# A change to a kernel

A Trainium2 kernel in raw Bass. Each change is traced through the code before it is run; then its result is given, and at the end why.

## The inputs

From the reference program:

~~~python
kernel_name = 'mk_adaln_d1_jaxref_r8_e04ca5'
~~~

The reference program's inputs, by name, type and shape:

~~~text
L0_attn_x: float32 [8, 256, 256]
L0_attn_qkv_w: float32 [768, 256]
L0_attn_proj_w: float32 [256, 256]
L0_attn_proj_b: float32 [256]
L0_ffn_gate_w: float32 [16, 256]
L0_ffn_w1: bfloat16 [16, 176, 256]
L0_ffn_w2: bfloat16 [16, 256, 176]
L0_ffn_w3: bfloat16 [16, 176, 256]
L0_ffn_sw1: bfloat16 [352, 256]
L0_ffn_sw2: bfloat16 [256, 352]
L0_ffn_sw3: bfloat16 [352, 256]
L0_c: float32 [8, 256]
L0_wmod: float32 [256, 1536]
~~~

## The kernel

This version passes the check below. Parts that the changes do not touch are left out, as marked.

~~~python
from contextlib import ExitStack
import concourse.bass as bass
import numpy as np
from concourse import mybir
F32 = mybir.dt.float32
I32 = mybir.dt.int32
BF16 = mybir.dt.bfloat16
ALU = mybir.AluOpType
ACT = mybir.ActivationFunctionType
AX = mybir.AxisListType
B, N, D = 8, 256, 256
T = B * N
P = 128
C = D // P
TT = T // P
U = N // P
HEADS, HD, WIN = 32, 8, 8
QB = 16
KB = 2 * QB
GH = 8
OC = GH * HD
G = D // OC
BL = P // QB
# ... lines 24 to 26 left out
E, I, SI, TOPK = 16, 176, 352, 2
IH = I // 2
SK = -(-SI // P)
PARTS = 3
PB = 32 * PARTS
NS = (T * TOPK + E * (P - 1)) // P
RING = 4
GT = 4
GROUPS = TT // GT
STAGE = E * SI
EXACT = 3
ROUND = (0, TT - 3 * U, TT)
ROUNDS = len(ROUND) - 1
MOST = max(z - a for a, z in zip(ROUND, ROUND[1:]))
WARM = 30
ZEROED = B
PIECE = 1024
# ... lines 44 to 53 stand in the diff
BCW = P + U * BL * QB + 2 * P
def build(nc, x, wqkvT, projT, proj_b, cT, wmod, gateT, w13T, w2T, sw13T, sw2T, cf, cb, out):
    ctx = ExitStack()
    with ctx:
        def sb(name, shape, dt=F32):
            return ctx.enter_context(nc.sbuf_tensor(name, shape, dt))
        def sem(name):
            return ctx.enter_context(nc.semaphore(name))
        class Region:
            def __init__(self, tensor):
                self.tensor, self.at = tensor, 0
            def take(self, pattern, shape, dt=F32):
                n = int(np.prod([v for v in shape])) * (2 if dt == BF16 else 4) // 4
                v = self.tensor[:, self.at:self.at + n]
                self.at += n
                assert self.at <= self.tensor.shape[1]
                if dt != F32:
                    v = v.bitcast(dt)
                if len(shape) == 1:
                    return v
                names = pattern.split()
                return v.rearrange(f"p ({pattern}) -> p {pattern}", **dict(zip(names[1:], shape[1:])))
# ... lines 76 to 80 left out
        late = Region(second_region)
        last = Region(second_region)
        xT_region = sb("xT_region", [P, C * T])
        xT = xT_region[:, :].rearrange("p (c t) -> p c t", c=C)
        early = Region(xT_region)
        early.at = C * T - 11 * D
        xs = sb("xs", [P, TT, D])
        cft = sb("cft", [P, FCW])
# ... lines 89 to 101 left out
        gbb = sb("gbb", [P, B, D])
# ... lines 103 to 110 left out
        xn = attn.take("u d", (U, D,))
        hT = attn.take("c n", (C, N,))
        region = sb("region", [P, 12288])
        at = C * GH * N
        qbd = region[:, 0:at].rearrange("p (c h n) -> p c h n", c=C, h=GH)
        kT = attn.take("c n", (C, PADN,))
        qT = attn.take("c n", (C, N,))
        vS = attn.take("u d", (U, D,))
        S = region[:, at:at + 2048].rearrange("p (u g q) -> p u g q", u=U, g=GH)
        PT = region[:, at + 2048:at + 4096].rearrange("p (u g q) -> p u g q", u=U, g=GH)
        vbd = region[:, at + 4096:at + 8192].rearrange("p (b o f) -> p b o f", o=G, f=OC)
        vbd_h = region[:, at + 4096:at + 8192].rearrange("p (b m h) -> p b m h", m=KB, h=GH)
        mx = sb("mx", [P, U, NBLK])
        rsum = attn.take("u c t", (U, C, P,))
        w13_late = region[:, 0:STAGE // 2].bitcast(BF16)
        w13 = [v.rearrange("p (e i) -> p e i", e=E) for v in (staged, w13_late)]
        yk = region[:, 0:TOPK * TT * D].rearrange("p (k t d) -> p k t d", k=TOPK, t=TT)
        w2 = sb("w2", [IH, 2, E, D])
# ... lines 129 to 137 stand in the diff
        cand = sb("cand", [P, MOST, E])
        oh = sb("oh", [P, TOPK, TT, E])
        ohb = sb("ohb", [P, TT + 1, E], BF16)
        top = sb("top", [P, TOPK, TT])
        rtop = sb("rtop", [P, TOPK, TT])
        gatew = sb("gatew", [P, TOPK, TT])
        den = sb("den", [P, TT])
        have = sb("have", [P, E])
        tiles_of = sb("tiles_of", [P, ROUNDS + 1, E])
        behind = sb("behind", [P, ROUNDS + 1, E])
# ... lines 148 to 184 stand in the diff
        addmask = cbt[:, P:P + U * BL * QB].rearrange("p (u x q) -> p u x q", u=U, q=2 * QB)
        bank = [ctx.enter_context(nc.psum_tensor(f"bank{i}", [P, 1024], F32)) for i in range(4)]
        SP = [bank[0], bank[1]]
        SPV = [SP[u][:, :].rearrange("p (x h y t) -> p x h y t", x=BL // 2, h=GH, y=2) for u in range(U)]
        ZP = [bank[2][:, u * 512:u * 512 + D].rearrange("p (c t) -> p c t", c=C) for u in range(U)]
        SM = [SP[u][:, 0:D].rearrange("p (c t) -> p c t", c=C) for u in range(U)]
        M0 = bank[3][:, 0:512]
        M1 = bank[3][:, 512:1024]
        M = [M0, M1]
        MB = [M[u][:, 0:C * P].rearrange("p (c t) -> p c t", c=C) for u in range(U)]
        LG = M1[:, C * P:C * P + U * E].rearrange("p (u e) -> p u e", u=U)
        def pair(n):
            return bank[(n + (n >= SK * AHEAD)) % 2]
        def SA(n):
            return pair(n)[:, 0:GT * P]
        def SB(n):
            return pair(n)[:, 512:512 + GT * P]
        def UP(s):
            return bank[0][:, (s % 2) * 512:(s % 2) * 512 + 2 * I]
        def RTP(s):
            return bank[1][:, (s % 2) * 512:(s % 2) * 512 + C * P]
        def HT(s):
            return bank[2][0:IH, (s % 2) * 512:(s % 2) * 512 + 2 * P].rearrange("p (k t) -> p k t", t=P)
# ... lines 208 to 217 stand in the diff
            "st", "mv", "ve", "rs", "xn", "mu", "h"))
        xT_p, xT_s, lg_p, lg_s = (sem(n) for n in ("xT_p", "xT_s", "lg_p", "lg_s"))
        ld_g, ld_sw, ld_ew, ld_late = (sem(n) for n in ("ld_g", "ld_sw", "ld_ew", "ld_late"))
        su_p, su_s, su_m, sy_p, sy_s, sh_s = (sem("s" + n) for n in ("u_p", "u_s", "u_m", "y_p", "y_s", "h_s"))
        rt, ohb_s, rank_p, rank_s, pos_s, gate_s, row_w = (sem(n) for n in (
            "rt", "ohb_s", "rank_p", "rank_s", "pos_s", "gate_s", "row_w"))
# ... lines 224 to 230 stand in the diff
        hi_s, less_s, mid_s, lo_s = (sem("part_" + n) for n in ("hi", "less", "mid", "lo"))
        fetch = [sem(f"fetch{k}") for k in range(RING)]
        put = [sem(f"put{k}") for k in range(RING)]
        ld_y = [sem(f"ld_y{k}") for k in range(B)]
        f_a, f_b, f_c, f_d, f_e = (sem("f_" + n) for n in "abcde")
        ld_c, ld_cf, ld_qkv, ld_cb, ld_wp = (sem("ld_" + n) for n in ("c", "cf", "qkv", "cb", "wp"))
        warm_s = sem("warm_s")
        ld_x = [sem(f"ld_x{k}") for k in range(B)]
        ld_wm = [sem(f"ld_wm{k}") for k in range(3)]
        mod_c = sem("mod_c")
        c_exp, c_den, c_inv, c_silu = (sem("c_" + n) for n in ("exp", "den", "inv", "silu"))
        mod_p, mod_r, g_sgn, g_abs, g_fin, modT_p, modT_s, mod_st, mod_ld, ld_gb = (sem(n) for n in (
            "mod_p", "mod_r", "g_sgn", "g_abs", "g_fin", "modT_p", "modT_s", "mod_st", "mod_ld", "ld_gb"))
        pads, v_z, q_e, v_w, v_e, pb_s = (sem(n) for n in ("pads", "v_z", "q_e", "v_w", "v_e", "pb_s"))
        ln_st, ln_mv, ln_ve, ln_rs, ln_xn = (sem("ln_" + n) for n in ("st", "mv", "ve", "rs", "xn"))
        hT_p, hT_s, q_p, q_s, k_p, k_s, v_p, v_s = (sem(n) for n in (
            "hT_p", "hT_s", "q_p", "q_s", "k_p", "k_s", "v_p", "v_s"))
        s_p, s_m, s_t, s_mx, s_sub = (sem("s_" + n) for n in ("p", "m", "t", "mx", "sub"))
        pt_p, pt_s, sm_p, z_p, z_r, o_s, pr_p, ga_s, x1_s = (sem(n) for n in (
            "pt_p", "pt_s", "sm_p", "z_p", "z_r", "o_s", "pr_p", "ga_s", "x1_s"))
        st_out = sem("st_out")
        block = ctx.enter_context(nc.Block())
        def wait(eng, s, v):
            if not (isinstance(v, int) and v <= 0):
                eng.wait_ge(s, v)
# ... lines 256 to 260 left out
        def _(sp):
            sp.dma_start(cts[:, :, :], cT.rearrange("(c p) b -> p c b", p=P)).then_inc(ld_c, 16)
            wmod_t = wmod.rearrange("(c p) n -> p c n", p=P)
            def load_wmod(k):
                sp.dma_start(wms[:, :, k * 512:(k + 1) * 512], wmod_t[:, :, k * 512:(k + 1) * 512]).then_inc(ld_wm[k], 16)
            def load_x(b):
                sp.dma_start(xs[:, U * b:U * b + U, :], x_t[:, U * b:U * b + U, :]).then_inc(ld_x[b], 16)
# ... lines 268 to 272 left out
            sp.wait_ge(pads, 4)
            for k in range(2):
                for r in (0, WIN + N):
                    sp.dma_start(vd[k, r:r + WIN], vbd[0:WIN, 0].rearrange("p o f -> p (o f)")).then_inc(v_z, 16)
            def spread_q(b):
                wait(sp, q_s, b + 1)
                wait(sp, s_p, U * b)
                for h in range(GH // 2 if b == 0 else GH):
                    sp.dma_start(qbd[h:P:GH, :, h, :], qT[h:P:GH, :, :]).then_inc(q_e, 16)
            def values_out(b):
                wait(sp, v_s, b + 1)
                wait(sp, v_e, 16 * G * (b - 1))
                sp.dma_start(vd[b % 2, WIN:WIN + N].rearrange("(u p) d -> p u d", p=P), vS[:, :, :]).then_inc(v_w, 16)
            def values_in(b):
                wait(sp, v_w, 16 * (b + 1))
                wait(sp, z_p, U * b)
                for o in range(G):
                    rows = vd[b % 2, :, OC * o:OC * (o + 1)]
                    sp.dma_start(vbd[KB * o:KB * (o + 1), :, o, :],
                                 bass.AP(rows.tensor, rows.offset, [[D, KB], [QB * D, N // QB], [1, OC]])).then_inc(v_e, 16)
            def modulation(b):
                wait(sp, l2_h, b - 1)
                wait(sp, mod_ld, 16 * b)
                sp.dma_start(modb[:, b % 2, :], moddram[b, 2 * D:5 * D].partition_broadcast(P)).then_inc(mod_ld, 16)
            spread_q(0)
            sp.wait_ge(v_z, 16 * 4)
            values_out(0)
            sp.wait_ge(g_fin, 1)
            sp.dma_start(moddram, modrow[:, :]).then_inc(mod_st, 16)
            values_in(0)
            load_x(2)
            sp.wait_ge(mod_st, 16)
# ... lines 305 to 312 left out
                if b + 1 < B:
                    modulation(b + 1)
                    values_in(b + 1)
            sp.dma_start(gbb[:, :, :], bass.AP(moddram.tensor, moddram.offset + 5 * D,
                                               [[0, P], [6 * D, B], [1, D]])).then_inc(ld_gb, 16)
# ... lines 318 to 336 stand in the diff
                sp.dma_start(out_t[b], xs[:, U * b:U * b + U, :]).then_inc(st_out, 16)
            sp.wait_ge(st_out, 16 * B)
        @block.gpsimd
        def _(gp):
            gp.memset(pb[:, :], 0.0).then_inc(pads, 1)
            gp.memset(kT[:, :, :], 0.0).then_inc(pads, 1)
            gp.wait_ge(c_silu, 1)
            gp.memset(qbd, 0.0).then_inc(pads, 1)
# ... lines 345 to 351 stand in the diff
            gp.memset(behind[:, 0], 0.0)
            gp.memset(apart[:, 4], 0.0).then_inc(pads, 1)
            gp.wait_ge(ld_cf, 16)
            def rstd1(b):
                wait(gp, ln_ve, b + 1)
                gp.tensor_tensor(rstd[:, :], ve[:, :], nhalf, ALU.pow).then_inc(ln_rs, 1)
            def rstd2(b):
                wait(gp, l2_ve, b + 1)
                gp.tensor_tensor(rstd2s[:, :], ve2[:, :], nhalf, ALU.pow).then_inc(l2_rs, 1)
            def modulated(b):
                wait(gp, l2_xn, b + 1)
# ... lines 363 to 368 stand in the diff
                gp.tensor_tensor(hx[:, U * b:U * b + U, :], h2[:, :, :],
                                 modb[:, b % 2, D:2 * D].unsqueeze(1).to_broadcast([P, U, D]), ALU.add).then_inc(l2_h, 1)
            def place_rows(r, i):
                if i == 0:
                    gp.wait_ge(pos_s, r + 1)
# ... lines 374 to 380 stand in the diff
                if after > 1:
                    rstd1(it + 2)
                if not first:
                    modulated(it - 1)
                if after == 0:
# ... lines 386 to 392 stand in the diff
            rstd2(B - 1)
            for i in range(FIRST, TOPK * ROUND[1]):
                place_rows(0, i)
# ... lines 396 to 403 stand in the diff
                                      oob_is_err=False).then_inc(put[s % RING], 16)
            for s in range(NS):
                give(s)
        @block.scalar
        def _(act):
            act.dma_start(cft[:, :], cf).then_inc(ld_cf, 16)
# ... lines 410 to 414 left out
            act.wait_ge(pads, 1)
# ... lines 416 to 426 left out
            def keep_q(b):
                wait(act, q_p, b + 1)
                wait(act, q_e, 16 * GH * b)
                act.activation(qT[:, :, :].rearrange("p c n -> p (c n)"), M1, ACT.Copy).then_inc(q_s, 1)
            def keep_k(b):
                wait(act, k_p, b + 1)
                if b == 0:
                    act.wait_ge(pads, 2)
                wait(act, s_p, U * b)
                act.activation(kT[:, :, WIN:WIN + N], M0.rearrange("p (c n) -> p c n", c=C), ACT.Copy).then_inc(k_s, 1)
            def keep_v(b):
                wait(act, v_p, b + 1)
                wait(act, v_w, 16 * b)
                act.activation(vS[:, :, :].rearrange("p u d -> p (u d)"), M1, ACT.Copy).then_inc(v_s, 1)
            def turned_h(b):
# ... lines 442 to 444 left out
                for u in range(U):
                    t = U * b + u
                    last = act.activation(xT[:, :, t * P:(t + 1) * P], MB[u], ACT.Copy)
# ... lines 448 to 450 left out
                act.activation(score[:, U * b:U * b + U, :], LG, ACT.Exp, scale=-1.0).then_inc(lg_s, 1)
            def exponent(it, u):
                n = U * it + u
                wait(act, pt_p, n + 1)
                wait(act, z_p, n - U + 1)
# ... lines 456 to 462 stand in the diff
                n = STAGE // 2
                act.dma_start(staged[:, k * n:(k + 1) * n], w13T[:, k * n:(k + 1) * n]).then_inc(ld_ew, 16)
            def piece(i):
                if i < C:
                    act.wait_ge(ld_sw, 32)
                    last = act.activation(sw13[:, i], sw13_came[:, i], ACT.Copy)
                elif i == C:
                    last = act.activation(sw2[:, :, :].rearrange("p f d -> p (f d)"), sw2_came, ACT.Copy)
                else:
                    k, j = divmod(i - C - 1, E * D // PIECE)
                    act.wait_ge(ld_w2[k], 16)
                    at = slice(j * PIECE, (j + 1) * PIECE)
                    if k == 1:
                        act.wait_ge(wide_s, C + 1 + E * D // PIECE)
                    last = act.activation(w2[:, k].rearrange("p e d -> p (e d)")[:, at], w2_came[k][:, at], ACT.Copy)
                last.then_inc(wide_s, 1)
# ... lines 479 to 504 left out
            act.wait_ge(pads, 7)
# ... lines 506 to 511 left out
            act.wait_ge(pads, 4)
# ... lines 513 to 518 left out
            def silu_g(n):
                p = SI - (SK - 1) * P if n % SK == SK - 1 else P
                wait(act, su_p, n + 1)
                wait(act, su_m, n - 1)
                act.activation(act_g[0:p, n % 2, :], SA(n)[0:p], ACT.Silu).then_inc(su_s, 1)
            silu_g(0)
            turned_h(B - 1)
            silu_g(1)
            gate_exp(B - 1)
            silu_g(2)
            act.wait_ge(z_p, TT)
# ... lines 530 to 535 stand in the diff
                act.activation(act_s[:, s % 2, :], UP(s)[:, 0:I], ACT.Silu).then_inc(silu_s, 1)
            def high(s):
                wait(act, rT_p, s + 1)
                wait(act, up_p, s - 1)
                act.activation(parts[:, s % 2, 0], RTP(s), ACT.Copy).then_inc(hi_s, 1)
            def middle(s):
                wait(act, less_s, s + 1)
                act.activation(parts[:, s % 2, 1], rest[:, s % 2], ACT.Copy).then_inc(mid_s, 1)
            def result(s):
                wait(act, y_p, s + 1)
                wait(act, put[s % RING], 16 * (s // RING))
                act.activation(yo[:, s % RING, :], YP(s), ACT.Copy).then_inc(yo_s, 1)
# ... lines 548 to 556 left out
            for s in range(NS):
# ... lines 558 to 567 left out
            def scaled_y(b):
                act.wait_ge(ld_y[b], 16 * TOPK)
# ... lines 570 to 582 left out
        def _(dve):
            def stats(xt, k):
# ... lines 585 to 592 left out
                dve.tensor_scalar(ve[:, :], mv[:, :, 1], EPS, None, ALU.add).then_inc(ln_ve, 1)
# ... lines 594 to 606 left out
            dve.tensor_scalar(csig[:, :, :], csig[:, :, :], 1.0, None, ALU.add).then_inc(c_den, 1)
# ... lines 608 to 610 left out
            dve.tensor_tensor(cts[:, :, :], cts[:, :, :], csig[:, :, :], ALU.mult).then_inc(c_silu, 1)
            dve.wait_ge(mod_p, 1)
            dve.tensor_copy(modrow[:, 0:D], bank[0][0:B, 0:D])
            dve.tensor_scalar(modrow[:, D:2 * D], bank[0][0:B, D:2 * D], 1.0, None, ALU.add).then_inc(mod_c, 1)
# ... lines 615 to 621 left out
            dve.tensor_copy(modrow[:, 5 * D:6 * D], bank[1][0:B, D:2 * D]).then_inc(mod_r, 1)
# ... lines 623 to 637 left out
            def by_window(it, u):
# ... lines 639 to 641 left out
                dve.tensor_tensor(S[:, u].rearrange("p g (m t) -> p (g m) t", t=QB),
                                  SP[u][:, :].rearrange("p (m t) -> p m t", t=QB),
                                  window.unsqueeze(1).to_broadcast([P, BL * GH, QB]), ALU.mult).then_inc(s_m, 1)
# ... lines 645 to 650 left out
            def less_maximum(it, u):
# ... lines 652 to 654 left out
                dve.tensor_reduce(mx[:, u], sv, AX.X, ALU.max).then_inc(s_mx, 1)
                wait(dve, s_mx, n + 1)
                dve.tensor_tensor(S[:, u].rearrange("p g (k j) -> p (g k) j", j=KB), sv,
                                  mx[:, u, :].unsqueeze(2).to_broadcast([P, NBLK, KB]), ALU.subtract).then_inc(s_sub, 1)
            def over_sum(it, u):
# ... lines 660 to 665 left out
                dve.tensor_tensor(OT[:, u], ZP[u], rsum[:, u], ALU.mult).then_inc(o_s, 1)
            def residual(it, u):
# ... lines 668 to 670 left out
                dve.tensor_tensor(ao[:, u], SP[u][:, 512:512 + D], modb[:, it % 2, 0:D], ALU.mult).then_inc(ga_s, 1)
                wait(dve, ga_s, n + 1)
                dve.tensor_tensor(xs[:, n, :], xs[:, n, :], ao[:, u], ALU.add).then_inc(x1_s, 1)
            def ln2_stats(it):
# ... lines 675 to 683 left out
                dve.tensor_scalar(ve2[:, :], mv2[:, :, 1], EPS, None, ALU.add).then_inc(l2_ve, 1)
# ... lines 685 to 692 left out
            def link(ins):
                links[0] += 1
                ins.then_inc(rt, 1)
                dve.wait_ge(rt, links[0])
# ... lines 697 to 713 left out
            def chosen(r):
                a, z = ROUND[r], ROUND[r + 1]
                dve.tensor_tensor(ohb[:, a:z, :], oh[:, 0, a:z], oh[:, 1, a:z], ALU.add).then_inc(ohb_s, 1)
            def ranked(r):
# ... lines 718 to 720 left out
                link(dve.tensor_tensor(score[:, a:z], ranks[:, 0:n * E].rearrange("p (t e) -> p t e", e=E),
                                       have[:, :].unsqueeze(1).to_broadcast([P, n, E]), ALU.add))
                dve.tensor_tensor(have[:, :], have[:, :], ranks[:, n * E:(n + 1) * E], ALU.add).then_inc(rank_s, 1)
                dve.wait_ge(rank_s, r + 1)
            new, shift, diff, keep, last_shift = (apart[:, q] for q in range(5))
            def new_tiles(r):
                link(dve.tensor_scalar(cnti[:, :], have[:, :], float(P - 1), None, ALU.add))
                link(dve.tensor_scalar(cnti[:, :], cnti[:, :], P.bit_length() - 1, None, ALU.arith_shift_right))
                link(dve.tensor_copy(tiles_of[:, r + 1], cnti[:, :]))
                link(dve.tensor_tensor(new, tiles_of[:, r + 1], tiles_of[:, r], ALU.subtract))
                link(dve.tensor_tensor_scan(behind[:, r + 1], one, new, behind[:, r, E - 1:E], ALU.mult, ALU.add))
                link(dve.tensor_tensor(shift, behind[:, r + 1], tiles_of[:, r + 1], ALU.subtract))
                link(dve.tensor_tensor(diff, last_shift, shift, ALU.subtract))
            def placed(r):
                a, z = ROUND[r], ROUND[r + 1]
                n = [P, z - a, E]
                rank, near = score[:, a:z], cand[:, 0:z - a]
                link(dve.scalar_tensor_tensor(near, rank, 1.0 / P,
                                              tiles_of[:, r].unsqueeze(1).to_broadcast(n), ALU.mult, ALU.is_lt))
                link(dve.tensor_tensor(near, near, diff.unsqueeze(1).to_broadcast(n), ALU.mult))
                link(dve.tensor_tensor(near, near, shift.unsqueeze(1).to_broadcast(n), ALU.add))
# ... lines 742 to 747 stand in the diff
                link(dve.scalar_tensor_tensor(keep, new, 0.0, diff, ALU.is_gt, ALU.mult))
                link(dve.tensor_tensor(last_shift, last_shift, keep, ALU.subtract))
            def main(it, first, after):
                if after == 0:
                    ranked(0)
# ... lines 753 to 778 left out
                if after:
                    by_window(it + 1, 0)
                    turn_s(it + 1, 0)
                residual(it, 1)
            def modulated(b):
# ... lines 784 to 789 stand in the diff
                dve.tensor_tensor(hx[:, U * b:U * b + U, :], h2[:, :, :],
                                  modb[:, b % 2, D:2 * D].unsqueeze(1).to_broadcast([P, U, D]), ALU.add).then_inc(l2_h, 1)
            dve.wait_ge(ld_pb, 16 * PARTS)
            dve.tensor_copy(pb3[:, :], pb[:, :]).then_inc(pb_s, 1)
            for k in range(1, PARTS):
                dve.wait_ge(pb_s, 2 * k - 1)
                for q in range(k, PARTS):
                    a = slice(32 * q, 32 * q + 32)
# ... lines 798 to 800 left out
                for q in range(k, PARTS):
                    a = slice(32 * q, 32 * q + 32)
                    last = dve.tensor_copy(pb3[a, :], pb[a, :])
                last.then_inc(pb_s, 1)
            by_window(0, 0)
            turn_s(0, 0)
            over(main)
# ... lines 808 to 887 stand in the diff
                wait(dve, lo_s, s - 1)
                dve.tensor_tensor(rest[:, s % 2], RTP(s), parts[:, s % 2, 0], ALU.subtract).then_inc(less_s, 1)
            def low(s):
                wait(dve, mid_s, s + 1)
                dve.tensor_tensor(parts[:, s % 2, 2], rest[:, s % 2], parts[:, s % 2, 1], ALU.subtract).then_inc(lo_s, 1)
            def hidden(s):
                wait(dve, silu_s, s + 1)
                wait(dve, ht_p, s - 1)
                dve.tensor_tensor(hid[:, s % 2, :], act_s[:, s % 2, :], UP(s)[:, I:2 * I], ALU.mult).then_inc(hid_s, 1)
            def turned_hidden(s):
                wait(dve, ht_p, s + 1)
                wait(dve, y_p, s - 1)
                dve.tensor_copy(hT2[0:IH, s % 2], HT(s)).then_inc(ht_s, 1)
            less_high(0)
            less_high(1)
            low(0)
            low(1)
            less_high(2)
            hidden(0)
# ... lines 907 to 912 stand in the diff
                    low(s + 3)
                if s + 2 < NS:
# ... lines 915 to 920 stand in the diff
                    k = U * b + u
                    last = dve.scalar_tensor_tensor(yk[:, 0, k], yk[:, 1, k], gatew[:, 1, k:k + 1], yk[:, 0, k],
                                                    ALU.mult, ALU.add)
                last.then_inc(f_b, 1)
            def with_shared(t):
                dve.wait_ge(f_b, t // U + 1)
                dve.wait_ge(sy_p, t + 1)
                dve.tensor_tensor(yk[:, 0, t], YP(t), yk[:, 0, t], ALU.add).then_inc(sy_s, 1)
# ... lines 929 to 935 stand in the diff
                dve.wait_ge(f_c, b + 1)
                dve.wait_ge(sh_s, min(U * b + U, GT * AHEAD))
                v = xs[:, U * b:U * b + U, :]
                dve.tensor_tensor(v, v, yk[:, 0, U * b:U * b + U, :], ALU.add).then_inc(f_d, 1)
            times_b(6)
            times_b(7)
            times_b(8)
            for k in range(RING):
                dve.wait_ge(put[k], 16 * len(range(k, NS, RING)))
            times_b(9)
            combine(0)
            times_b(10)
            combine(1)
            modulated_y(0)
            times_b(11)
# ... lines 951 to 980 left out
        def _(pe):
# ... lines 982 to 1104 left out
            def up_shared(n):
                g, f = divmod(n, SK)
                p = SI - (SK - 1) * P if f == SK - 1 else P
                wait(pe, su_m, n - 1)
# ... lines 1109 to 1112 left out
                last.then_inc(su_p, 1)
            def count(r):
                pe.wait_ge(ohb_s, r + 1)
                pe.wait_ge(k_s, B)
                a, z = ROUND[r], ROUND[r + 1]
                n = z - a
                pe.matmul(ranks[:, 0:n * E], before, ohb[:, a:z, :].rearrange("p t e -> p (t e)"),
                          start=True, stop=False, skip_group_check=True)
                for t in range(n):
                    last = pe.matmul(ranks[:, (t + 1) * E:(n + 1) * E].rearrange("p (t e) -> p t e", e=E), onesb,
                                     ohb[:, a + t, :].unsqueeze(1).to_broadcast([P, n - t, E]), start=False,
                                     stop=t == n - 1, skip_group_check=True)
                last.then_inc(rank_p, 1)
            def main(it, first, after):
# ... lines 1127 to 1146 left out
                if not after:
                    pe.wait_ge(wide_s, C + 1)
                    pe.wait_ge(ga_s, TT - 1)
# ... lines 1150 to 1157 left out
            make_v(0)
            pe.wait_ge(mod_r, 1)
            pe.wait_ge(ld_cb, 16)
            scores(0, 0)
            over(main)
# ... lines 1163 to 1194 stand in the diff
                for c in range(C):
                    last = pe.transpose(RTP(s)[:, c * P:(c + 1) * P], rows[:, s % RING, c * P:(c + 1) * P], ident)
                last.then_inc(rT_p, 1)
            held = [pe.alloc_register(f"expert_of_tile{k}") for k in range(RING)]
            later = [pe.alloc_register(f"expert_of_late_tile{k}") for k in range(RING)]
            experts = [None] * NS
            def load_experts(i):
                regs = (held, later)[i % 2][:NS - RING * i]
                pe.reg_load(regs, expert[0:1, 1 + RING * i:1 + RING * i + len(regs)])
                experts[RING * i:RING * i + len(regs)] = [pe.snap(r, min_val=0, max_val=E - 1) for r in regs]
# ... lines 1205 to 1212 left out
            def turn_hidden(s):
                wait(pe, hid_s, s + 1)
                wait(pe, ht_s, s - 1)
                for k in range(2):
                    last = pe.transpose(HT(s)[:, k, :], hid[:, s % 2, k * IH:(k + 1) * IH], ident)
                last.then_inc(ht_p, 1)
            def down(s):
                wait(pe, ht_s, s + 1)
                wait(pe, yo_s, s - 1)
                for k in range(2):
                    last = pe.matmul(YP(s), hT2[0:IH, s % 2, k, :], w2[:, k, bass.ds(experts[s], 1), :],
                                     start=k == 0, stop=k == 1)
                last.then_inc(y_p, 1)
            pe.wait_ge(su_m, SK * AHEAD)
            pe.wait_ge(ld_ew, 32)
            pe.wait_ge(ld_late, 16)
            pe.wait_ge(wide_s, 11)
            pe.wait_ge(exp_s, 1)
# ... lines 1231 to 1237 left out
            for s in range(NS):
                turn_hidden(s)
                if s == NS - 1:
                    up_shared(SK * AHEAD)
                if s + 2 < NS:
                    if (s + 2) % RING == 0:
                        load_experts((s + 2) // RING)
                    up(s + 2)
# ... lines 1246 to 1252 stand in the diff
            pe.wait_ge(yo_s, NS)
            for g in range(AHEAD, GROUPS):
                down_shared(g)
_OUT = (B, N, D)
def kernel(**inputs):
    import numpy as np
# ... lines 1259 to 1261 left out
    a = {k: np.asarray(v) for k, v in inputs.items()}
    row = np.arange(P)
    t, j = np.arange(QB), np.arange(KB)
    d = j[:, None] - WIN - t[None, :]
    inside = (d >= -WIN) & (d < WIN)
    m = np.where(inside, (WIN - np.abs(d) / 2.0) / WIN * HD ** -0.5, 1.0)
    cf = np.zeros((P, FCW), np.float32)
    cf[:, slice(*FC["ident"])] = np.eye(P)
    cf[:, slice(*FC["window"])] = np.tile(m, (G, 1))
# ... lines 1271 to 1280 stand in the diff
    cb[:, BCW - 2 * P:BCW - P] = row[:, None] < row[None, :]
    cb[:, BCW - P:] = 1.0
    key = QB * np.arange(U * BL)[:, None] + j[None, :] - WIN
    ok = inside[:, None, :] & ((key >= 0) & (key < N)).T[:, :, None]
    cb[:, P:P + U * BL * QB] = np.tile(np.where(ok, 0.0, -1e30).reshape(KB, -1), (G, 1))
    cb = cb.astype(ml_dtypes.bfloat16)
    o, e, h = np.meshgrid(np.arange(G), np.arange(HD), np.arange(GH), indexing="ij")
    head_first = ((o * GH + h) * HD + e).ravel()
    j, e, w = np.meshgrid(np.arange(G), np.arange(HD), np.arange(GH), indexing="ij")
    by_four = ((w * G + j) * HD + e).ravel()
    w, j, e = np.meshgrid(np.arange(GH), np.arange(G), np.arange(HD), indexing="ij")
    head_last = ((w * G + j) * HD + e).ravel()
    wqkv = a["L0_attn_qkv_w"]
    wqkvT = np.concatenate([wqkv[k * D + order] for k, order in enumerate((head_first, head_first, by_four))], axis=0).T
    w13 = np.concatenate([a["L0_ffn_w1"], a["L0_ffn_w3"]], axis=1)
    sw13 = np.concatenate([a["L0_ffn_sw1"], a["L0_ffn_sw3"]], axis=0)
    sw2 = np.zeros((SK * P, D), a["L0_ffn_sw2"].dtype)
    sw2[:SI] = a["L0_ffn_sw2"].T
    arrays = {
        "gateT": a["L0_ffn_gate_w"].T,
        "w13T": w13.reshape(E, 2 * I, C, P).transpose(3, 2, 0, 1).reshape(P, -1),
        "w2T": a["L0_ffn_w2"].reshape(E, D, 2, IH).transpose(3, 2, 0, 1),
# ... lines 1303 to 1321 left out
~~~

## The check

Each version is built for the chip and then run in the instruction-level simulator with its race detector on. The run must end, and the outputs must be finite and agree with the reference within bounds. A version can fail by a data race, a semaphore race, a deadlock, NaN or inf, wrong values, a read of memory that it has not written, or a refusal by the build. The simulator fills memory that was never written with NaN and refuses most reads of bytes that still belong to an earlier tile. The race detector takes semaphore waits and drains, with what follows from them, as order. Queue order serves between TensorE's matmuls and transposes, except in the row-tile case below; on another engine it does not order a compute instruction's write after an earlier compute instruction's read, whatever the distance. It also counts as data races, when nothing orders them, two engines on one PSUM bank and 32-partition quadrant, reads included; two matmuls from different row tiles of one tiling mode into one bank and quadrant; and two Pool instructions in which different Q7 cores both read or both write the same 16 partitions, the cores being counted from each operand's start partition. A wait on an engine's compute instruction covers its earlier compute instructions. Most reads of SBUF or PSUM bytes last written under another tensor's name are refused, padding included.

## Change 1, to the kernel above

~~~diff
--- before.py
+++ after.py
@@ -44,10 +44,10 @@
 PIECES = ((), (0, 1), (2, 3), (4, 5), (6, 7), (8, 9), (10,), ())
 AHEAD = 2
 NONE = 8192
+RW = D + 2
 FC = {}
 _w = 0
-for _n, _k in (("ident", P), ("window", QB), ("octets", KB), ("nhalf", 2), ("rev", E), ("lane", P), ("tile", NS),
-               ("turn", TOPK * TT), ("row1", 1), ("one", E)):
+for _n, _k in (("ident", P), ("window", QB), ("octets", KB), ("nhalf", 2), ("rev", E), ("row", 1), ("token", TT), ("one", E)):
     FC[_n] = (_w, _w + _k)
     _w += _k
 FCW = _w
@@ -129,9 +129,10 @@
         OT = attn.take("u c t", (U, C, P,))
         ao = attn.take("u d", (U, D,))
         h2 = sb("h2", [P, U, D])
-        hx = sb("hx", [P, TT, D])
+        hxw = sb("hxw", [P, TT, RW])
+        hx = hxw[:, :, 0:D]
         gws = sb("gws", [P, C, E])
-        zeros = sb("zeros", [P, D])
+        zeros = sb("zeros", [P, RW])
         sw13 = sb("sw13", [P, C, 2 * SI])
         sw2 = sb("sw2", [P, SK, D])
         score = sb("score", [P, TT, E])
@@ -148,37 +149,35 @@
         apart = sb("apart", [P, 5, E])
         cnti = sb("cnti", [P, E], I32)
         pos = sb("pos", [P, TOPK * TT])
-        posi = sb("posi", [P, 3, TOPK * TT], I32)
-        posf = sb("posf", [P, 2, TOPK * TT])
+        posi = sb("posi", [P, 1, TOPK * TT], I32)
         act_g = late.take("j t", (2, GT * P,))
         hid_g = late.take("j f t", (2, SK, GT * P,))
-        yg = late.take("j d", (2, D,))
-        lane_oh = [xT[:, k, 0:T // 2].bitcast(BF16).rearrange("p (t l) -> p t l", l=P) for k in range(TOPK)]
-        tile_oh = late.take("k s", (TOPK * TT, NS,), BF16)
-        val = late.take("k v s", (TOPK * TT, 2, NS,), BF16)
-        owner = late.take("s e", (NS, E,))
-        slot = sb("slot", [P, 4, NS])
+        kept = region[:, TOPK * TT * D:TOPK * TT * D + GT * AHEAD * D].rearrange("p (t d) -> p t d", d=D)
+        owner = late.take("e", (ROUNDS * E,))
+        owners = late.take("j", (1,))
+        diagonal = late.take("s", (NS + NS % 2,), BF16)[:, 0:NS]
+        left_of = sb("left_of", [P, NS])
         sloti = sb("sloti", [P, NS], I32)
         expert = sb("expert", [P, NS + 2], I32)
-        rows = last.take("j d", (RING, D,))
+        at_rows = (TOPK * TT + GT * AHEAD) * D
+        rows = region[:, at_rows:at_rows + RING * RW].rearrange("p (j d) -> p j d", d=RW)
         parts = last.take("j m t", (2, EXACT, C * P,), BF16)
         rest = last.take("j t", (2, C * P,))
         act_s = last.take("j w", (2, I,))
         hid = last.take("j w", (2, I,))
         hT2 = last.take("j k t", (2, 2, P,))
         yo = last.take("j d", (RING, D,))
-        came = hx[:, U:].rearrange("p t d -> p (t d)").bitcast(BF16)
+        came = hxw[:, U:].rearrange("p t d -> p (t d)").bitcast(BF16)
         sw13_came = came[:, 0:C * 2 * SI].rearrange("p (c i) -> p c i", c=C)
         sw2_came = came[:, C * 2 * SI:C * 2 * SI + SK * D]
         w2_came = [w2[:, 1].rearrange("p e d -> p (e d)").bitcast(BF16)[:, 0:E * D],
-                   hx[0:IH, TT // 2:].rearrange("p t d -> p (t d)").bitcast(BF16)]
-        STAGED = {1: 3, 4: 8, 5: 9, 6: 10, 7: 11}
+                   hxw[0:IH, TT // 2:].rearrange("p t d -> p (t d)").bitcast(BF16)[:, 0:E * D]]
+        STAGED = {1: 3, 4: 9, 5: 10, 6: 11, 7: 11}
         ident = cft[:, FC["ident"][0]:FC["ident"][1]]
         window = cft[:, FC["window"][0]:FC["window"][1]]
         octets = cft[:, FC["octets"][0]:FC["octets"][1]]
         nhalf = cft[:, FC["nhalf"][0]:FC["nhalf"][1]]
-        rev, lane, tileno, turn, row1, one = (cft[:, FC[n][0]:FC[n][1]] for n in (
-            "rev", "lane", "tile", "turn", "row1", "one"))
+        rev, rowno, token, one = (cft[:, FC[n][0]:FC[n][1]] for n in ("rev", "row", "token", "one"))
         identb = cbt[:, 0:P]
         before = cbt[:, BCW - 2 * P:BCW - P]
         onesb = cbt[:, BCW - P:BCW]
@@ -208,10 +207,10 @@
         def YP(s):
             return bank[3][:, (s % 2) * 512:(s % 2) * 512 + D]
         ranks = M0[:, C * P:C * P + (MOST + 1) * E]
-        sitting = bank[2][:, 512:512 + 2 * NS]
+        owned_by = bank[2][:, 0:NS]
         vd = nc.dram_tensor("vd", [2, PADN, D], F32, kind="Internal").ap()
         moddram = nc.dram_tensor("moddram", [B, 6 * D], F32, kind="Internal").ap()
-        hslots = nc.dram_tensor("hslots", [NS * P, D], F32, kind="Internal").ap()
+        hslots = nc.dram_tensor("hslots", [NS * P, RW], F32, kind="Internal").ap()
         hslots_t = hslots.rearrange("(s p) d -> p s d", p=P)
         yrows = nc.dram_tensor("yrows", [TOPK * T, D], F32, kind="Internal").ap()
         l2_st, l2_mv, l2_ve, l2_rs, l2_xn, l2_mu, l2_h = (sem("l2_" + n) for n in (
@@ -224,7 +223,7 @@
         row_z = sem("row_z")
         wide_s = sem("wide_s")
         ld_w2 = [sem(f"ld_w2{k}") for k in range(2)]
-        val_s, slot_p, who_s, exp_s = (sem(n) for n in ("val_s", "slot_p", "who_s", "exp_s"))
+        own_s, own_p, exp_s, base_s, sya_s, to_s = (sem(n) for n in ("own_s", "own_p", "exp_s", "base_s", "sya_s", "to_s"))
         up_p, silu_s, hid_s, ht_p, ht_s, y_p = (sem("m_" + n) for n in ("up", "silu", "hid", "ht", "hts", "y"))
         ld_pb = sem("ld_pb")
         rT_p, yo_s = (sem(n) for n in ("rT_p", "yo_s"))
@@ -318,19 +317,18 @@
             def load_rows(s):
                 if s == 0:
                     sp.wait_ge(row_w, 16 * TOPK * TT)
-                if s == 0:
-                    sp.wait_ge(su_m, SK * AHEAD)
                 wait(sp, rT_p, s - RING + 1)
+                wait(sp, to_s, s - RING + 1)
                 sp.dma_start(rows[:, s % RING, :], hslots[P * s:P * s + P]).then_inc(fetch[s % RING], 16)
             for s in range(NS):
                 load_rows(s)
-            y_t = yrows.rearrange("(k b u p) d -> b p k u d", k=TOPK, u=U, p=P)
+            y_t = yrows.rearrange("(b u p k) d -> b p k u d", k=TOPK, u=U, p=P)
             sp.wait_ge(y_p, NS)
             for k in range(RING):
                 sp.wait_ge(put[k], 16 * len(range(k, NS, RING)))
             for b in range(B):
                 for k in range(TOPK):
-                    sp.dma_start(yk[:, k, U * b:U * b + U, :], y_t[b, :, k]).then_inc(ld_y[b], 16)
+                    sp.dma_start(yk[:, k, U * b:U * b + U, :], y_t[b, :, TOPK - 1 - k]).then_inc(ld_y[b], 16)
             out_t = out.rearrange("(b u p) d -> b p u d", u=U, p=P)
             for b in range(B):
                 sp.wait_ge(f_d, b + 1)
@@ -345,7 +343,9 @@
             gp.memset(vbd, 0.0).then_inc(pads, 1)
             gp.memset(ones_row[:, :], 1.0)
             gp.memset(ohb[:, :, :], 0.0).then_inc(pads, 1)
-            gp.memset(zeros[:, :], 0.0).then_inc(pads, 1)
+            gp.memset(zeros[:, 0:D], 0.0)
+            gp.memset(zeros[:, D:D + 1], float(NONE))
+            gp.memset(zeros[:, D + 1:], 0.0).then_inc(pads, 1)
             gp.memset(expert[:, :], 0)
             gp.memset(have[:, :], 0.0)
             gp.memset(tiles_of[:, 0], 0.0)
@@ -363,6 +363,7 @@
                 wait(gp, mod_ld, 16 * (b + 1))
                 if b in STAGED:
                     gp.wait_ge(wide_s, STAGED[b])
+                gp.tensor_copy(hxw[:, U * b:U * b + U, D], token[:, U * b:U * b + U])
                 gp.tensor_tensor(h2[:, :, :], h2[:, :, :],
                                  modb[:, b % 2, 2 * D:3 * D].unsqueeze(1).to_broadcast([P, U, D]), ALU.mult).then_inc(l2_mu, 1)
                 wait(gp, l2_mu, b + 1)
@@ -374,7 +375,7 @@
                 k, t = divmod(i, ROUND[r + 1] - ROUND[r])
                 t += ROUND[r]
                 gp.indirect_dma_start(hslots, bass.IndirectOffsetOnAxis(ap=posi[:, 0, k * TT + t:k * TT + t + 1], axis=0),
-                                      hx[:, t, :], None).then_inc(row_w, 16)
+                                      hxw[:, t, :], None).then_inc(row_w, 16)
             def main(it, first, after):
                 if not first:
                     rstd2(it - 1)
@@ -386,7 +387,7 @@
                     gp.wait_ge(row_z, 16 * ZEROED)
                     for i in range(FIRST):
                         place_rows(0, i)
-            FIRST = 6
+            FIRST = 4
             rstd1(0)
             rstd1(1)
             over(main)
@@ -396,8 +397,7 @@
             for i in range(TOPK * (ROUND[2] - ROUND[1])):
                 place_rows(1, i)
             def give(s):
-                if s == 0:
-                    gp.wait_ge(who_s, 2)
+                wait(gp, to_s, s + 1)
                 wait(gp, yo_s, s + 1)
                 gp.indirect_dma_start(yrows, bass.IndirectOffsetOnAxis(ap=sloti[:, s:s + 1], axis=0),
                                       yo[:, s % RING, :], None, bounds_check=TOPK * T - 1,
@@ -456,7 +456,7 @@
                 act.activation(PT[:, u].rearrange("p h q -> p (h q)"), SP[u][:, :], ACT.Exp).then_inc(pt_s, 1)
             def zero(k):
                 a, z = k * NS // ZEROED, (k + 1) * NS // ZEROED
-                act.dma_start(hslots_t[:, a:z], zeros[:, :].unsqueeze(1).to_broadcast([P, z - a, D])).then_inc(row_z, 16)
+                act.dma_start(hslots_t[:, a:z], zeros[:, :].unsqueeze(1).to_broadcast([P, z - a, RW])).then_inc(row_z, 16)
             def load_second(k):
                 act.dma_start(w2_came[k], w2T[:, k].rearrange("p e d -> p (e d)")).then_inc(ld_w2[k], 16)
             def load_first(k):
@@ -530,6 +530,9 @@
             act.dma_start(w13_late, w13T[:, STAGE:]).then_inc(ld_late, 16)
             for n in range(3, SK * AHEAD):
                 silu_g(n)
+            for t in range(GT * AHEAD):
+                wait(act, sy_p, t + 1)
+                act.activation(kept[:, t], YP(t), ACT.Copy).then_inc(sya_s, 1)
             def silu(s):
                 wait(act, up_p, s + 1)
                 wait(act, hid_s, s - 1)
@@ -742,6 +745,8 @@
                 link(dve.scalar_tensor_tensor(near, near, float(P), rank, ALU.mult, ALU.add))
                 link(dve.tensor_tensor(oh[:, :, a:z], oh[:, :, a:z],
                                        near.unsqueeze(1).to_broadcast([P, TOPK, z - a, E]), ALU.mult))
+                dve.wait_ge(wide_s, STAGED[B - 1])
+                dve.tensor_copy(hxw[:, a:z, D + 1], rtop[:, 0, a:z])
                 pos_r = pos[:, :].rearrange("p (k t) -> p k t", k=TOPK)[:, :, a:z]
                 link(dve.tensor_reduce(pos_r, oh[:, :, a:z], AX.X, ALU.add))
                 dve.tensor_copy(posi[:, 0].rearrange("p (k t) -> p k t", k=TOPK)[:, :, a:z], pos_r).then_inc(pos_s, 1)
@@ -784,6 +789,7 @@
                 dve.wait_ge(l2_xn, b + 1)
                 dve.wait_ge(mod_ld, 16 * (b + 1))
                 dve.wait_ge(wide_s, STAGED[b])
+                dve.tensor_copy(hxw[:, U * b:U * b + U, D], token[:, U * b:U * b + U])
                 dve.tensor_tensor(h2[:, :, :], h2[:, :, :],
                                   modb[:, b % 2, 2 * D:3 * D].unsqueeze(1).to_broadcast([P, U, D]), ALU.mult).then_inc(l2_mu, 1)
                 dve.wait_ge(l2_mu, b + 1)
@@ -808,80 +814,56 @@
             ln2_stats(B - 1)
             ln2_apply(B - 1)
             modulated(B - 1)
-            TK = TOPK * TT
             def gates():
                 link(dve.tensor_tensor(den[:, :], top[:, 0], top[:, 1], ALU.add))
                 link(dve.reciprocal(den[:, :], den[:, :]))
                 dve.tensor_tensor(gatew[:, :, :], top[:, :, :], den[:, :].unsqueeze(1).to_broadcast([P, TOPK, TT]),
                                   ALU.mult).then_inc(gate_s, 1)
-            def owners(r):
-                link(dve.tensor_tensor(owner[:, :, :], tileno.unsqueeze(2).to_broadcast([P, NS, E]),
-                                       behind[:, r + 1].unsqueeze(1).to_broadcast([P, NS, E]), ALU.is_ge))
-                link(dve.tensor_reduce(slot[:, 2 + r], owner[:, :, :], AX.X, ALU.add))
+            def behinds():
+                link(dve.tensor_tensor(owner, rowno.to_broadcast([P, ROUNDS * E]),
+                                       behind[:, 1:].rearrange("p r e -> p (r e)"), ALU.is_ge))
+                link(dve.tensor_reduce(owners, owner, AX.X, ALU.add))
+                dve.tensor_scalar(diagonal, ident[:, 0:NS], owners, None, ALU.mult).then_inc(own_s, 1)
             def owned():
-                link(dve.tensor_tensor(slot[:, 2], slot[:, 2], slot[:, 3], ALU.add))
-                link(dve.tensor_copy(expert[:, 1:NS + 1], slot[:, 2]))
+                dve.wait_ge(own_p, 1)
+                dve.tensor_scalar(left_of[:, :], owned_by, -1.0, float(ROUNDS * E), ALU.mult, ALU.add)
+                link(dve.tensor_copy(expert[:, 1:NS + 1], owned_by))
                 dve.tensor_scalar(expert[:, 1:NS + 1], expert[:, 1:NS + 1], E - 1, None, ALU.bitwise_and).then_inc(exp_s, 1)
-            def lanes():
-                dve.wait_ge(pos_s, ROUNDS)
-                link(dve.tensor_scalar(posi[:, 1], posi[:, 0], P - 1, None, ALU.bitwise_and))
-                link(dve.tensor_scalar(posi[:, 2], posi[:, 0], P.bit_length() - 1, None, ALU.arith_shift_right))
-                link(dve.tensor_copy(posf[:, :, :], posi[:, 1:3]))
-            def lane_onehot(k):
-                wait(dve, su_p, SK * AHEAD)
-                dve.tensor_tensor(lane_oh[k], lane.unsqueeze(1).to_broadcast([P, TT, P]),
-                                  posf[:, 0, k * TT:(k + 1) * TT].unsqueeze(2).to_broadcast([P, TT, P]), ALU.is_equal).then_inc(val_s, 1)
-            def tile_onehot():
-                link(dve.tensor_tensor(tile_oh[:, :, :], tileno.unsqueeze(1).to_broadcast([P, TK, NS]),
-                                       posf[:, 1].unsqueeze(2).to_broadcast([P, TK, NS]), ALU.is_equal))
-                dve.tensor_tensor(val[:, :, 0], tile_oh[:, :, :], turn.unsqueeze(2).to_broadcast([P, TK, NS]), ALU.mult)
-                dve.tensor_scalar(val[:, :, 1], tile_oh[:, :, :], row1, None, ALU.mult).then_inc(val_s, 1)
-            def who():
-                dve.wait_ge(slot_p, 1)
-                dve.wait_ge(exp_s, 1)
-                dve.tensor_copy(slot[:, 0:2], sitting.rearrange("p (k s) -> p k s", k=2)).then_inc(who_s, 1)
-                dve.wait_ge(who_s, 1)
-                link(dve.scalar_tensor_tensor(slot[:, 2], slot[:, 0], float(P), slot[:, 1], ALU.mult, ALU.add))
-                link(dve.tensor_scalar(slot[:, 3], slot[:, 1], 0.0, float(NONE), ALU.is_equal, ALU.mult))
-                dve.scalar_tensor_tensor(sloti[:, :], slot[:, 2], -1.0, slot[:, 3], ALU.add, ALU.add).then_inc(who_s, 1)
             def times_b(n):
                 p = SI - (SK - 1) * P if n % SK == SK - 1 else P
                 g, f = divmod(n, SK)
                 wait(dve, su_s, n + 1)
                 wait(dve, sy_p, GT * (g - 1))
                 dve.tensor_tensor(hid_g[0:p, g % 2, f, :], act_g[0:p, n % 2, :], SB(n)[0:p], ALU.mult).then_inc(su_m, 1)
-            def base(t):
-                wait(dve, sy_p, t + 1)
-                dve.tensor_tensor(yg[:, t % 2, :], YP(t), gbb[:, t // U, :], ALU.mult).then_inc(sy_s, 1)
-                wait(dve, sy_s, t + 1)
-                dve.tensor_tensor(xs[:, t, :], xs[:, t, :], yg[:, t % 2, :], ALU.add).then_inc(sh_s, 1)
-            def bases(g):
-                for t in range(GT * g, GT * g + GT):
-                    base(t)
-            dve.wait_ge(ld_gb, 16)
+            def base(i):
+                t, add = divmod(i, 2)
+                if i == 0:
+                    dve.wait_ge(ld_gb, 16)
+                if add:
+                    dve.wait_ge(base_s, t + 1)
+                    dve.tensor_tensor(xs[:, t, :], xs[:, t, :], kept[:, t], ALU.add).then_inc(sh_s, 1)
+                else:
+                    dve.wait_ge(sya_s, t + 1)
+                    dve.tensor_tensor(kept[:, t], kept[:, t], gbb[:, t // U, :], ALU.mult).then_inc(base_s, 1)
+            def goes_to(s):
+                wait(dve, fetch[s % RING], 16 * (s // RING + 1))
+                dve.scalar_tensor_tensor(sloti[:, s:s + 1], rows[:, s % RING, D + 1:D + 2], left_of[:, s:s + 1],
+                                         rows[:, s % RING, D:D + 1], ALU.is_equal, ALU.add).then_inc(to_s, 1)
             times_b(0)
-            owners(0)
             times_b(1)
             chances(1)
             pick(0, 1)
             pick(1, 1)
             chosen(1)
             times_b(2)
-            times_b(3)
             ranked(1)
             new_tiles(1)
             placed(1)
+            times_b(3)
+            behinds()
             times_b(4)
-            owners(1)
+            times_b(5)
             owned()
-            lanes()
-            times_b(5)
-            tile_onehot()
-            bases(0)
-            lane_onehot(0)
-            bases(1)
-            lane_onehot(1)
-            who()
             gates()
             def less_high(s):
                 wait(dve, hi_s, s + 1)
@@ -907,6 +889,8 @@
             low(2)
             less_high(3)
             hidden(1)
+            for s in range(4):
+                goes_to(s)
             for s in range(NS):
                 turned_hidden(s)
                 if s + 3 < NS:
@@ -915,6 +899,9 @@
                     hidden(s + 2)
                 if s + 4 < NS:
                     less_high(s + 4)
+                    goes_to(s + 4)
+                if 1 < s < 2 * GT * AHEAD + 2:
+                    base(s - 2)
             def combine(b):
                 dve.wait_ge(f_a, b + 1)
                 for u in range(U):
@@ -929,7 +916,7 @@
             def modulated_y(b):
                 dve.wait_ge(f_b, b + 1)
                 if b >= AHEAD * GT // U:
-                    dve.wait_ge(sy_s, U * b + U)
+                    dve.wait_ge(sy_s, U * b + U - GT * AHEAD)
                 v = yk[:, 0, U * b:U * b + U, :]
                 dve.tensor_tensor(v, v, gbb[:, b, :].unsqueeze(1).to_broadcast([P, U, D]), ALU.mult).then_inc(f_c, 1)
             def finish(b):
@@ -1163,32 +1150,33 @@
             def down_shared(g):
                 wait(pe, su_m, SK * (g + 1))
                 for i in range(GT):
-                    wait(pe, sy_s, GT * g + i - 1)
+                    if g < AHEAD:
+                        wait(pe, sya_s, GT * g + i - 1)
+                    else:
+                        wait(pe, sy_s, GT * (g - AHEAD) + i - 1)
                     for f in range(SK):
                         p = SI - (SK - 1) * P if f == SK - 1 else P
                         last = pe.matmul(YP(i), hid_g[0:p, g % 2, f, i * P:(i + 1) * P], sw2[0:p, f, :],
                                          start=f == 0, stop=f == SK - 1)
                     last.then_inc(sy_p, 1)
-            def sitters():
-                pe.wait_ge(val_s, 1 + TOPK)
-                for k in range(TOPK * TT):
-                    last = pe.matmul(sitting, lane_oh[k // TT][:, k % TT, :], val[:, k].rearrange("p v s -> p (v s)"),
-                                     start=k == 0, stop=k == TOPK * TT - 1)
-                last.then_inc(slot_p, 1)
+            def turn_owners():
+                pe.wait_ge(own_s, 1)
+                pe.matmul(owned_by, onesb, diagonal, start=True, stop=True).then_inc(own_p, 1)
             pe.wait_ge(ga_s, TT)
             up_shared(1)
             turn_h(B - 1)
             gate(B - 1)
             up_shared(2)
+            count(1)
             up_shared(3)
-            count(1)
             up_shared(4)
             up_shared(5)
             pe.wait_ge(lg_s, B)
             pe.wait_ge(rank_s, ROUNDS)
             for g in range(AHEAD):
                 down_shared(g)
-            sitters()
+                if g == 0:
+                    turn_owners()
             def turn_rows(s):
                 wait(pe, fetch[s % RING], 16 * (s // RING + 1))
                 wait(pe, less_s, s - 1)
@@ -1246,7 +1234,7 @@
                 if s + 4 < NS:
                     turn_rows(s + 4)
                 if s == 0:
-                    pe.wait_ge(sh_s, GT * AHEAD)
+                    pe.wait_ge(sya_s, GT * AHEAD)
                 down(s)
             for n in range(SK * AHEAD + 1, SK * GROUPS):
                 up_shared(n)
@@ -1271,10 +1259,8 @@
     cf[:, slice(*FC["octets"])] = (row // KB)[:, None] == (np.arange(KB) // HD)[None, :]
     cf[:, slice(*FC["nhalf"])] = -0.5
     cf[:, slice(*FC["rev"])] = E - np.arange(E)
-    cf[:, slice(*FC["lane"])] = row
-    cf[:, slice(*FC["tile"])] = np.arange(NS)
-    cf[:, slice(*FC["turn"])] = np.arange(TOPK * TT)
-    cf[:, slice(*FC["row1"])] = row[:, None] + 1
+    cf[:, slice(*FC["row"])] = row[:, None]
+    cf[:, slice(*FC["token"])] = TOPK * (row[:, None] + P * np.arange(TT))
     cf[:, slice(*FC["one"])] = 1.0
     cb = np.zeros((P, BCW), np.float32)
     cb[:, 0:P] = np.eye(P)
~~~

### Trace

1. Hunks in order.
- Constants: `RW = 258`; the `FC` tables become row, token and one.
- Buffers: `hxw [P,16,258]`, `zeros [P,258]`; `rows` moves into `region`, where `kept` is new; `yg`, `tile_oh`, `val`, `slot` go; `owner` is reshaped; `owners`, `diagonal`, `left_of` come. `last` now starts with `parts`.
- `came` and `w2_came` go through `hxw`; `STAGED` changes.
- PSUM: `owned_by = bank[2][:, 0:NS]`. `hslots` rows widen to 258.
- Semaphores: `own_s`, `own_p`, `base_s`, `sya_s`, `to_s` are new.
- SP: `load_rows` loses the `su_m` wait and gains `to_s`; the `yrows` layout is now token-major.
- Pool: zero rows carry NONE, token column copied, scatter of `hxw`, FIRST 4, `give` waits `to_s`.
- ACT: `zero` at RW, `kept` copies with `sya_s`.
- DVE: column D+1, token column, `behinds`, `owned`, `base`, `goes_to`, `modulated_y` count.
- PE: `down_shared` waits, `turn_owners`, `count(1)` one step earlier, `sya_s` before `down`.
- Host: new tables.

2. Sizes. NS = (4096+2032)//128 = 47. `kept` is region 8192..10240 and `rows` is 10240..11272, below 12288. `hxw[0:IH, 8:]` gives 8*258*2 = 4128 bf16, cut to 4096. All fit.

3. Are the old users of region 8192..12288 finished? That is `vbd`, last read under `z_p`. ACT has `act.wait_ge(z_p, TT)` before the `kept` copies. SP loads `rows` after `row_w` 512, which follows `pos_s` 2 from DVE, and DVE's round 1 comes after its `residual` work on the last batch. Closed.

4. The removed `sp.wait_ge(su_m, 6)` guarded `rows` over `act_g`. Offset 0 of `last` now holds `parts` (768 columns), then `rest`. `high(0)` waits `rT_p` 1; PE issues `turn_rows(0)` after `down_shared(1)`, which waits `su_m` 6. So every `times_b(0..5)` read of `act_g` is done before `parts` is written. `rest` 768..1280 touches `hid_g` from 1024; DVE reaches it through `hi_s`, after the PE matmuls that read `hid_g`. Closed for the start of the expert loop.

5. The end of the loop has the reverse overlay. Old `last`: rows 0..1024, parts ..1792, rest ..2304, act_s ..2656, hid ..3008, hT2 ..3520, yo 3520..4544. New: parts 0..768, rest ..1280, act_s ..1632, hid ..1984, hT2 ..2496, yo 2496..3520. In `late`, by the printed takes, `act_g` is 0..1024, `hid_g` j=0 is 1024..2560 and j=1 is 2560..4096.

6. `times_b(6)` writes 1024..1536 (rest, act_s). It waits `su_s` 7, behind `su_p` 7; `up_shared(6)` stands after `turn_hidden(46)`, which waits `hid_s` 47. Closed. `times_b(7)` writes 1536..2048, with 1984..2048 in hT2 slot 0, read by `down(46)`. `up_shared(7)` is issued after `down(46)` on PE, and TensorE matmuls complete in program order. Closed by `for n in range(SK * AHEAD + 1, SK * GROUPS)`.

7. `times_b(8)`: f = 2, j = 0, partitions 0..95, columns 2048..2560. `yo` slot 0 is 2496..2752, so 2496..2560 is shared. What orders its last reader? Slot 0 is last used at s = 44 (44 % 4 = 0): `give(44)` reads it by DMA and raises `put[0]` to 192. `result(44)` waits `put[0]` only for 16*11 = 176, and no later `result` uses slot 0. PE's `wait_ge(yo_s, NS)` covers ACT's writes, not the DMA's reads. DVE waits `put[k]` in the loop after `times_b(8)`, just before `times_b(9)`. The old `yo` began at 3520, beyond j=0's end at 2560, so that placing was enough; now it is one call late. The Trainium skill's "DMA: Bandwidth & Descriptors" page gives only the full completion count as proof that a DMA has finished. Nothing printed carries 192 to `times_b(8)`: an unordered write over a DMA source. ACT's order around its last `silu_g` calls is left out; a `put` wait there is not shown.

8. Do the destinations come out right? `owner` compares s with `behind[1]` and `behind[2]`, 32 entries. A round-0 tile of expert e has e entries at or below s, and `behind[2]` contributes 0 since its scan starts from `behind[1][15]`. So `owned_by` is e there and 16+e for a round-1 tile. `left_of = 32 - owned_by` gives 32-e and 16-e. The row carries one `rtop` value, and a round-1 token may sit in a tile of either round. No single value can equal both. With `rev = 16 - e`, round-0 tiles never match: both picks of a token go to the even `yrows` row and the odd one stays unwritten, to be loaded by `y_t[b, :, TOPK - 1 - k]`. The lines of `pick` are left out, but the two values per expert already clash. This is a second fault: NaN or stale rows in `yk`.

9. Other waits. `placed` waits `wide_s` 11: 3 + 8 = 11 pieces, the last at index 6 of PIECES, before the final iteration. No cycle. Token columns written by Pool precede `l2_mu`, whose wait covers them.

10. `owned_by` in bank 2: DVE reads it before `hidden(0)`, and `turn_hidden(0)` waits `hid_s` 1. The pair banks for n < 6 are banks 0 and 1. `own_s` 1 orders `diagonal`, and `onesb` is bf16 too. Does `left_of` lack its own wait? The next `link` covers it before `goes_to`.

11. Slot ring: `load_rows(s)` waits `rT_p` and `to_s` at s-3; `goes_to(s+4)` needs load s+4, which needs `to_s` s+1, already given. `down_shared(2)` first waits `sy_s` -1, with `yo_s` 47 before it. `modulated_y(4)` waits `sy_s` 10-8 = 2. Counts agree.

12. Weighing. Two faults stand. The overlap of `times_b(8)` with `yo` slot 0 is met when DVE issues that call, before any `combine` on DVE. The destination fault shows when `yk` is loaded or computed on, which could be reported as unwritten or NaN data instead. The ordering fault does not depend on data, so a data race is the forecast.

Verdict before the run: it fails with a data race (chance of passing: 4 in 100).

### Result

The version failed with a data race.

~~~text
RaceCondition: Single-core race (core 0)
WRITE(yrows) without proper synchronization with prior op WRITE(yrows) that updates put0 to 16, but this WRITE only waited on put0 >= 0. Both are SDMA packets (numbered per (queue, engine) ring, over the whole run, in the order their producers registered them): prior is packet #32 on SWDGE queue 0 (qPoolDynamic) engine 1; current is packet #34 on SWDGE queue 0 (qPoolDynamic) engine 1: same ring (engine 1), but no packet from #32 up to (not including) #34 carries DMB or WB, and a bit on the later packet itself orders nothing before it. Remedy: DMB or WB on the earlier packet (or one between the [cut]
Prior Instruction I-610 :  PL DMACopy out=[dt.float32@yrows_set:[[256, 4096], [1, 256]]] in=[dt.float32@second_region_set+2496:[[7680, 128], [1, 256]], dt.int32@sloti_set:[[47, 128], [1, 1]], R[Pool_val_4095_608]] queue=qPoolDynamic mode=Copy oob_is_err=False cce_op=AluOpType.bypass single_packet=False ant_dge_precooked=False  update:S[put0]+=16
Current Instruction I-620 :  PL DMACopy out=[dt.float32@yrows_set:[[256, 4096], [1, 256]]] in=[dt.float32@second_region_set+3008:[[7680, 128], [1, 256]], dt.int32@sloti_set+2:[[47, 128], [1, 1]], R[Pool_val_4095_618]] queue=qPoolDynamic mode=Copy oob_is_err=False cce_op=AluOpType.bypass single_packet=False ant_dge_precooked=False  update:S[put2]+=16
~~~

## Trying a fix

Step 8: in round-0 tiles `left_of` never equals `rtop`, so one token's two picks, in tiles 0 and 2 (I-610, `put0`; I-620, `put2`), likely share an even `yrows` row. The message is cut. `left_of` must count within its round; step 7's late `put` wait is mended too.

~~~diff
--- before.py
+++ after.py
@@ -827,7 +827,9 @@
             def owned():
                 dve.wait_ge(own_p, 1)
-                dve.tensor_scalar(left_of[:, :], owned_by, -1.0, float(ROUNDS * E), ALU.mult, ALU.add)
                 link(dve.tensor_copy(expert[:, 1:NS + 1], owned_by))
                 dve.tensor_scalar(expert[:, 1:NS + 1], expert[:, 1:NS + 1], E - 1, None, ALU.bitwise_and).then_inc(exp_s, 1)
+                dve.wait_ge(exp_s, 1)
+                link(dve.tensor_copy(left_of[:, :], expert[:, 1:NS + 1]))
+                link(dve.tensor_scalar(left_of[:, :], left_of[:, :], -1.0, float(E), ALU.mult, ALU.add))
             def times_b(n):
                 p = SI - (SK - 1) * P if n % SK == SK - 1 else P
@@ -927,7 +929,7 @@
             times_b(6)
             times_b(7)
-            times_b(8)
             for k in range(RING):
                 dve.wait_ge(put[k], 16 * len(range(k, NS, RING)))
+            times_b(8)
             times_b(9)
             combine(0)
~~~

With `left_of` = 16 - e in tiles of both rounds, the first pick matches `rtop` and takes the odd row, the second the even one, so no two gives share a row. Padding rows stay at 8192, out of bounds. The earlier `put` waits depend only on `give`, so they close no cycle. The risk is that `rtop` is written in a left-out line and may not be 16 - e, or that a further overlay was hidden. Chance of passing: 82 in 100.

The patched version passed the check.

The run confirms distinct destinations and an order the detector accepts; the patched version was not run on a chip. The patch cures the fault and keeps the packed rows. That `rtop` is 16 - e rests on left-out lines of `pick`. Moving the `put` waits gives up the overlap of `times_b(8)` with the last gives. For the overlay `put[0]` alone would do; no run tested that hunk alone.

## Why change 1 failed

The rule, from the Trainium skill's page "DMA: Bandwidth & Descriptors": the same engine and queue alone do not order a DMA's write after an earlier DMA's write, and the page has the issuing engine wait on the earlier one's semaphore, so in this kernel gives with no such wait between them need distinct rows. In change 1 `owned_by` counts the entries of both rounds, so `float(ROUNDS * E)` minus it is 32 - e in a round-0 tile, which the stored `rtop` never equals, and both picks of a token in such tiles go to its even row. Before the change, `turn` and `row1` carried the pick and token in `val`, and `who()` turned them into one `yrows` row per pick. A chip is harmed: for such a token one contribution is overwritten and the odd row is never written.

The trace in hindsight. The forecast of a data race came true by another cause than the one it chose, though step 8 had derived the real one. Step 12 is false: "The destination fault shows when `yk` is loaded or computed on". The two writes to one row already collide in the expert loop, before `times_b(8)`. Step 12 chose the `yo` overlap of step 7. The arithmetic of step 7 holds, but the run stopped before reaching it, and it rests partly on left-out ACT lines. The patched version leaves `yo` at 2496 and has DVE wait for `put[0]` at 192 before `times_b(8)`.

To carry over. When a change computes scatter rows by comparing a stored code with a per-tile count, evaluate both for a tile of each round, and treat two copies sent to one row with no wait between them as unordered writes at the scatter itself, not only as bad data at the later load.
